# A change to a kernel

A Trainium2 kernel in Tile. Each change is traced through the code before it is run; then its result is given, and at the end why.

## The inputs

From the reference program:

~~~python
kernel_name = 'mk_conv_seq_d1_conv_nchw384_a830e4'
def setup_inputs(seed: int = 0):
    np.random.seed(seed)
    _w = jnp.asarray
    def _rec_inputs():
        import jax
        import jax.numpy as jnp
        _gk = jax.random.key(seed)
        x = -0.0005058 + 1 * jax.random.normal(jax.random.fold_in(_gk, 1), (4, 384, 48, 48), jnp.float32)
        return x
    x = _rec_inputs()
    def _L0_conv_setup():
        import jax, jax.numpy as jnp
        import numpy as np
        from jax import lax
        DIM = 384
        NUM_HEADS = 8
        HEAD_DIM = DIM // NUM_HEADS
        KS = 7
        LN_EPS = 1e-06
        BN_EPS = 1e-05
        def _layernorm(t, g, b):
            mu = jnp.mean(t, axis=-1, keepdims=True)
            var = jnp.mean(jnp.square(t - mu), axis=-1, keepdims=True)
            return (t - mu) * lax.rsqrt(var + LN_EPS) * g + b
        key = jax.random.key(seed)
        ks = jax.random.split(key, 8)
        B, C, H, W = (4, DIM, 48, 48)
        x = jax.random.normal(ks[0], (B, C, H, W), dtype=jnp.float32)
        conv_w = jax.random.normal(ks[1], (C, 1, KS, KS), dtype=jnp.float32) * (1.0 / KS)
        bn_gamma = jnp.ones((C,), jnp.float32)
        bn_beta = jnp.zeros((C,), jnp.float32)
        bn_mean = jnp.zeros((C,), jnp.float32)
        bn_var = jnp.ones((C,), jnp.float32)
        ln_gamma = jnp.ones((C,), jnp.float32)
        ln_beta = jnp.zeros((C,), jnp.float32)
        qkv_w = jax.random.normal(ks[2], (3 * C, C), dtype=jnp.float32) * C ** (-0.5)
        qkv_b = jnp.zeros((3 * C,), jnp.float32)
        proj_w = jax.random.normal(ks[3], (C, C), dtype=jnp.float32) * C ** (-0.5)
        proj_b = jnp.zeros((C,), jnp.float32)
        return dict(x=x, conv_w=conv_w, bn_gamma=bn_gamma, bn_beta=bn_beta, bn_mean=bn_mean, bn_var=bn_var, ln_gamma=ln_gamma, ln_beta=ln_beta, qkv_w=qkv_w, qkv_b=qkv_b, proj_w=proj_w, proj_b=proj_b)
    _L0_conv_all = _L0_conv_setup()
    _L0_conv_in = {k: v for k, v in _L0_conv_all.items() if k in ('conv_w', 'bn_gamma', 'bn_beta', 'bn_mean', 'bn_var', 'ln_gamma', 'ln_beta', 'qkv_w', 'qkv_b', 'proj_w', 'proj_b', )}
    del _L0_conv_all
    return {
        "x": x,
        "L0_conv_conv_w": _L0_conv_in["conv_w"],
        "L0_conv_bn_gamma": _L0_conv_in["bn_gamma"],
        "L0_conv_bn_beta": _L0_conv_in["bn_beta"],
        "L0_conv_bn_mean": _L0_conv_in["bn_mean"],
        "L0_conv_bn_var": _L0_conv_in["bn_var"],
        "L0_conv_ln_gamma": _L0_conv_in["ln_gamma"],
        "L0_conv_ln_beta": _L0_conv_in["ln_beta"],
        "L0_conv_qkv_w": _L0_conv_in["qkv_w"],
        "L0_conv_qkv_b": _L0_conv_in["qkv_b"],
        "L0_conv_proj_w": _L0_conv_in["proj_w"],
        "L0_conv_proj_b": _L0_conv_in["proj_b"],
    }
~~~

## The kernel

This version passes the check below. Parts that the changes do not touch are left out, as marked.

~~~python
from collections import deque
from contextlib import ExitStack
from itertools import chain, cycle
import concourse.bass as bass
import concourse.tile as tile
from concourse import mybir
from concourse.masks import make_identity
from concourse._compat import with_exitstack
F32 = mybir.dt.float32
AF = mybir.ActivationFunctionType
ALU = mybir.AluOpType
AX = mybir.AxisListType
P = 128
NH = 8
HD = 48
KS = 7
LN_EPS = 1e-6
BN_EPS = 1e-5
SAFE = 1e15
RG = 8
BATCH = 6
# ... lines 22 to 28 stand in the diff
    tails = a[288:384].rearrange("(h c r) f -> h r c f", h=2, c=3)
    return [(0, heads[0]), (48, tails[0]), (64, heads[1]), (112, tails[1])]
@with_exitstack
def unshifted_pass(
    ctx: ExitStack,
    tc: tile.TileContext,
    x: bass.AP,
    conv_w: bass.AP,
    bn: bass.AP,
    ln: bass.AP,
    ln_pair: bass.AP,
    qk_b: bass.AP,
    v_b: bass.AP,
    qkv_wT: bass.AP,
    proj_wT: bass.AP,
    proj_b: bass.AP,
    out: bass.AP,
    inside: bass.AP,
    judge,
):
    nc = tc.nc
    B, C, N = x.shape
    W = 48
    H = N // W
    CC = C // P
    G = RG * W
    NG = N // G
    NB = G // P
    NP = NH // 2
    KB = N // P
    SCALE = float(HD) ** -0.5
    HA = HD + 1
    NT = B * NG
    PAD = KS // 2
    const = ctx.enter_context(tc.tile_pool(name="const", bufs=1))
# ... lines 64 to 78 stand in the diff
        for p0, piece in segments(src):
            by = tails if tails and p0 % 64 else queue
            by.dma_start(out=dst[p0 : p0 + piece.shape[0]], in_=piece)
    xn = {}
    def load_x(b, g):
        t = big.tile([P, CC, G], F32, tag=f"xn{g}", name=f"xn{b}_{g}")
        load_packed(t, x[b, :, g * G : (g + 1) * G])
        xn[b, g] = t
    slabs = {}
    def load_slab(b, g, tails=None):
        first, end = max(0, g * RG - PAD), min(H, (g + 1) * RG + PAD)
        t = work.tile([P, CC, (RG + 2 * PAD) * W], F32, tag="slab", name=f"slab{b}_{g}")
        load_packed(t[:, :, 0 : (end - first) * W], x[b, :, first * W : end * W], tails=tails)
        slabs[b, g] = (t, first, end)
    loads = ExitStack()
    loads.enter_context(
# ... lines 95 to 98 left out
    natural = const.tile([P, CC, T0 + 3], F32, tag="natural", name="natural")
    norms = const.tile([P, 6, CC], F32, tag="norms", name="norms")
    vec = const.tile([P, CC, T0 + 3], F32, tag="vec", name="vec")
    cw, shift, gain, beta = vec[:, :, 0:T0], vec[:, :, T0], vec[:, :, T0 + 1], vec[:, :, T0 + 2]
    inv = const.tile([P, CC], F32, tag="inv", name="inv")
    neg_half = const.tile([P, CC], F32, tag="neg_half", name="neg_half")
    qk_vec = const.tile([P, 2, CC], F32, tag="qk_vec", name="qk_vec")
    vbp = const.tile([P, CC, 1], F32, tag="vbp", name="vbp")
    pb = const.tile([P, CC], F32, tag="pb", name="pb")
    ident = const.tile([P, P], F32, tag="ident", name="ident")
    mean_w = const.tile([P, P], F32, tag="mean_w", name="mean_w")
    eps = const.tile([P, 1], F32, tag="eps", name="eps")
    nc.gpsimd.memset(neg_half, -0.5)
    make_identity(nc, ident)
    nc.gpsimd.memset(mean_w, 1.0 / C)
# ... lines 114 to 116 left out
    taps_in = big.tile([P, CC, T0], F32, tag="kt0", name="taps_in")
    nc.scalar.dma_start(out=taps_in, in_=conv_w)
    load_slab(0, 0)
    load_x(0, 0)
    nc.gpsimd.tensor_scalar_add(inv, norms[:, 3], BN_EPS)
    nc.gpsimd.tensor_tensor(inv, inv, neg_half, ALU.pow)
    nc.vector.tensor_copy(natural[:, :, T0 + 1 :], norms[:, 4:6].rearrange("p v c -> p c v"))
    nc.vector.tensor_mul(inv, inv, norms[:, 0])
    nc.vector.tensor_mul(natural[:, :, T0], norms[:, 2], inv)
    nc.vector.tensor_sub(natural[:, :, T0], norms[:, 1], natural[:, :, T0])
    for c in range(CC):
        nc.vector.tensor_scalar(
            natural[:, c, 0:T0], taps_in[:, c], inv[:, c : c + 1], None, ALU.mult
        )
    queues = cycle((nc.gpsimd, nc.scalar, nc.gpsimd))
    for c in range(CC):
        for r, n, first in ((0, HD, 0), (64, HD, 1), (48, 16, 6), (112, 16, 7)):
            head = first + 2 * c if first < 6 else first
            ch = head * HD + (16 * c if first >= 6 else 0)
            while n:
                part = min(n, P - ch % P)
                next(queues).dma_start(
                    out=vec[r : r + part, c, :],
                    in_=natural[ch % P : ch % P + part, ch // P, :],
                )
                r, n, ch = r + part, n - part, ch + part
    w_qk = const.tile([P, CC, 2, CC, P], F32, tag="w_qk", name="w_qk")
# ... lines 144 to 150 stand in the diff
    ]
    load_packed(w_v, qkv_wT[:, 2 * C :])
    load_packed(staged[1], qkv_wT[:, C : 2 * C])
    load_packed(staged[0], qkv_wT[:, 0:C])
    load_x(0, 1)
    for g in range(2, NG):
        load_x(0, g)
    with nc.allow_non_contiguous_dma(reason="a few vectors, once"):
        for j in range(2):
# ... lines 160 to 166 left out
    nc.gpsimd.dma_start(out=pb, in_=proj_b)
    load_packed(w_o, proj_wT)
# ... lines 169 to 171 left out
    def window(slab, a, g, first, end, c, tap):
        dy, dx = tap // KS - PAD, tap % KS - PAD
        r0, r1 = max(g * RG, -dy), min((g + 1) * RG, H - dy)
        c0, c1 = max(0, -dx), min(W, W - dx)
        if r0 >= r1:
            return None
        img = slab[:, c, : (end - first) * W].rearrange("p (h w) -> p h w", w=W)
        a = a.rearrange("p (h w) -> p h w", w=W)
        return (
            img[:, r0 + dy - first : r1 + dy - first, c0 + dx : c1 + dx],
            a[:, r0 - g * RG : r1 - g * RG, c0:c1],
        )
    def conv_ops(t):
        b, g = divmod(t, NG)
        if t + 1 < NT:
            load_slab(*divmod(t + 1, NG))
        slab, first, end = slabs[b, g]
        acc = work.tile([P, CC, G], F32, tag="acc", name=f"acc{t}", bufs=3)
# ... lines 190 to 192 left out
        for i, tap in enumerate(taps):
            for c in range(CC) if t or i >= PE_TAPS else range(1, CC):
                part = window(slab, acc[:, c, :], g, first, end, c, tap)
                if not part:
                    continue
                src, dst = part
                weight = cw[:, c, tap : tap + 1]
                if tap == taps[0]:
                    nc.vector.tensor_scalar(
                        dst, src, weight, shift[:, c : c + 1], ALU.mult, ALU.add
                    )
                else:
                    nc.vector.scalar_tensor_tensor(dst, src, weight, dst, ALU.mult, ALU.add)
                yield
    def diagonal(i):
        return diagonals[i // 6].rearrange("p i f -> p (i f)")[:, i % 6 * P : i % 6 * P + P]
# ... lines 209 to 220 stand in the diff
    def norm_slots(t):
        return (6, 9) if t else (8, 10)
# ... lines 223 to 237 stand in the diff
            time -= {(5, 1): 2.3, (6, 1): 2.2, (7, 1): 2.3, (9, 0): 0.4, (10, 0): 4.5}.get(
                (s, half), 0.0
            )
        return max(0.3, time)
    def spare_at_keys(g, h):
        time = 4.6 - {0: 0.6, 4: 1.2}.get(h, 0.0)
        if g < NG - X_LATER:
            time -= {0: 2.3, 2: 2.2, 4: 2.3}.get(h, 0.0)
        if 0 < g <= NG - X_LATER:
            time -= {1: 0.4, 3: 2.6}.get(h, 0.0)
        return time - {(1, 1): 2.7, (2, 1): 1.4}.get((g, h), 0.0)
    points, room = [], []
    for t in range(NT):
# ... lines 251 to 253 left out
        points += [("slot", t, s, h) for s in range(NSLOT) for h in range(2)]
        room += [spare(t, s, h) for s in range(NSLOT) for h in range(2)]
    each = CC * KS * KS
    due = [
        (points.index(("slot", t - 1, norm_slots(t - 1)[0], 0)), t * each) for t in range(1, NT)
    ]
    share = {}
    def plan(done):
        done = float(done)
        given = round(done)
        for i, point in enumerate(points):
            ahead = [(sum(room[i:end]), n - done) for end, n in due if end > i]
            rate = max((n / time for time, n in ahead[: 2 * NG]), default=0.0)
# ... lines 267 to 269 left out
    def convolve(*point):
        for _ in range(share[point]):
            next(stream)
    few = G // 32
    def spread(s):
        return s.rearrange("p (k i) -> p k i", i=1).to_broadcast([P, few, 32])
    class Norm:
        def __init__(self, src):
            self.src = src
# ... lines 279 to 284 stand in the diff
        def sum(self):
            self.add(self.src)
# ... lines 287 to 296 stand in the diff
        def root(self):
            y, u = self.buf[:, 1, :], self.buf[:, 2, :]
            nc.scalar.activation(u, self.m, AF.Ln, bias=eps)
            nc.scalar.activation(y, u, AF.Exp, scale=-0.5)
            nc.scalar.activation(u, y, AF.Square)
        def newton(self):
            y, u = self.buf[:, 1, :], self.buf[:, 2, :]
            nc.vector.scalar_tensor_tensor(u, self.m, eps, u, ALU.add, ALU.mult)
            nc.vector.scalar_tensor_tensor(u, u, -1.0, y, ALU.add, ALU.mult)
            nc.vector.scalar_tensor_tensor(y, u, -0.5, y, ALU.mult, ALU.add)
            return over_chunks(y)
        def out(self):
            part = work.tile([P, few], F32, tag="part", name="part")
            parts = dram.tile([32, 4, few], F32, tag="parts", name="parts")
            self.four = work.tile([P, 4 * few], F32, tag="four", name="four")
            nc.vector.transpose(self.buf[:, 1, :], self.buf[:, 0, :])
            nc.vector.tensor_reduce(
                part, self.buf[:, 1, :].rearrange("p (k i) -> p k i", i=32), AX.X, ALU.add
            )
            nc.sync.dma_start(out=parts.rearrange("i q k -> q i k"), in_=part)
            nc.sync.dma_start(
                out=self.four,
                in_=parts.rearrange("i q k -> i (q k)")
                .rearrange("(o i) f -> o i f", o=1)
                .to_broadcast([4, 32, 4 * few]),
            )
        def few_in(self):
            self.v = work.tile([P, few], F32, tag="few", name="few")
            nc.vector.tensor_reduce(
                self.v, self.four.rearrange("p (q k) -> p k q", k=few), AX.X, ALU.add
            )
        def few_centre(self):
            self.few_in()
            m = self.buf[:, 2, :]
            nc.vector.transpose(m, spread(self.v))
            nc.vector.scalar_tensor_tensor(
                self.src, over_chunks(m), -1.0 / C, self.src, ALU.mult, ALU.add
            )
        def few_variance(self):
            self.few_in()
            nc.vector.tensor_scalar(self.v, self.v, 1.0 / C, LN_EPS, ALU.mult, ALU.add)
        def few_root(self):
            self.y = work.tile([P, few], F32, tag="few_y", name="few_y")
            self.u = work.tile([P, few], F32, tag="few_u", name="few_u")
            nc.scalar.activation(self.u, self.v, AF.Ln)
            nc.scalar.activation(self.y, self.u, AF.Exp, scale=-0.5)
            nc.scalar.activation(self.u, self.y, AF.Square)
        def few_newton(self):
            u, y = self.u, self.y
            nc.vector.tensor_mul(u, u, self.v)
            nc.vector.scalar_tensor_tensor(u, u, -1.0, y, ALU.add, ALU.mult)
            nc.vector.scalar_tensor_tensor(y, u, -0.5, y, ALU.mult, ALU.add)
            nc.vector.transpose(self.buf[:, 2, :], spread(y))
            return over_chunks(self.buf[:, 2, :])
        def scale(self, rs):
            nc.vector.tensor_mul(self.src, self.src, rs)
    def project(dst, weights, src, n=G):
        for c in range(CC):
            nc.tensor.matmul(dst, lhsT=weights(c), rhs=src(c), start=c == 0, stop=c == CC - 1)
    def gather_tails(dst, src):
        for c in range(CC):
            for r in (0, 64):
                nc.sync.dma_start(
                    out=dst[r + 16 * c : r + 16 * c + 16], in_=src[r + HD : r + 64, c, :]
                )
    keys, values = {}, {}
    def from_x(b, g, before=None, ao=None):
# ... lines 364 to 372 stand in the diff
                r[:, :C],
                lambda c: src[:, c, blk * P : (blk + 1) * P],
                lambda c: w_v[:, c, :],
            )
            yield
            nc.scalar.copy(v[:, blk, :, 0:HD], r[:, :C].rearrange("p (h d) -> p h d", d=HD))
            yield
        def key(u, r):
            project(r[:, :G], lambda c: w_qk[:, c, 1, u, :], lambda c: src[:, c, :])
            yield
# ... lines 383 to 385 left out
            if u == CC - 1:
                gather_tails(k3, k)
            yield
        def query(u, r):
            project(r[:, :G], lambda c: w_qk[:, c, 0, u, :], lambda c: src[:, c, :])
            queries_of_group.append(r)
            yield
            if u == CC - 1:
                for i, q in enumerate(queries_of_group):
                    nc.scalar.activation(
                        src[:, i, :], q[:, :G], AF.Identity, bias=qkb[:, 0, i : i + 1]
                    )
            yield
        def output(co, r):
            project(r[:, :G], lambda c: w_o[:, c, co * P : (co + 1) * P], lambda c: ao[:, c, :])
            yield
            finish(before, co, r[:, :G])
            yield
        todo = [(value, i) for i in range(NB)] + [(key, i) for i in range(CC)]
        todo += [(query, i) for i in range(CC)]
# ... lines 406 to 412 stand in the diff
                next(step)
            yield
# ... lines 415 to 423 stand in the diff
                lambda c: staged[i][:, c, :] if i < 2 else w_v[:, c, :],
            )
    def rows_out(some):
        row = work.tile([P, C, CC], F32, tag="rb", name="row", bufs=1)
        row = row.rearrange("p c n -> p (c n)")[0:1, 0 : C * len(some)]
        row = row.rearrange("o (c n) -> o c n", n=len(some))
        for j, i in enumerate(some):
            nc.scalar.copy(row[:, :, j], rows[i])
        bias = dram.tile([C, len(some)], F32, tag=f"bias{some[0]}", name="bias", bufs=1)
        columns = const.tile(
            [P, CC, len(some)], F32, tag=f"columns{some[0]}", name=f"columns{some[0]}"
        )
        nc.scalar.dma_start(out=bias.rearrange("(o c) i -> o c i", o=1), in_=row)
        with nc.allow_non_contiguous_dma(reason="a few vectors, once"):
# ... lines 438 to 444 left out
        tails = staged[i][:, c, 288:384].rearrange("p (h u r) -> p h u r", h=2, r=16)
        for h in range(2):
            w = w_qk[:, c, i, :, 64 * h : 64 * h + 64]
            nc.scalar.mul(w[:, :, 0:HD], heads[:, :, h, :], gain[:, c : c + 1])
            nc.scalar.mul(w[:, :, HD:64], tails[:, h, :, :], gain[:, c : c + 1])
    def key_bias(columns):
        nc.vector.tensor_add(qkb[:, 1, :], qk_vec[:, 1, :], columns[:, :, 0])
        nc.vector.tensor_add(vbp, vbp, columns[:, :, 1:2])
    def query_bias(columns):
# ... lines 454 to 467 stand in the diff
        nc.vector.tensor_mul(acc, acc, rs)
    def query_end(t):
        acc = accs.pop(t)
        q = xn[divmod(t, NG)]
        q3 = work.tile([P, G], F32, tag="qt", name=f"qt{t}")
        queries[t] = q, q3
        for c in range(CC):
            nc.vector.scalar_tensor_tensor(
# ... lines 476 to 488 stand in the diff
            den = dram.tile([NH, G], F32, tag="den", name=f"den{t}")
# ... lines 490 to 546 stand in the diff
        residuals[t] = xr
    held = {}
    def hold(t):
# ... lines 550 to 563 stand in the diff
        nc.vector.scalar_tensor_tensor(
            xr[:, co, :], m, pb[:, co : co + 1], xr[:, co, :], ALU.add, ALU.add
        )
# ... lines 567 to 608 stand in the diff
        nonlocal n_first
        n_first += n
        for _ in range(n):
# ... lines 612 to 618 stand in the diff
    norm = Norm(xn[0, 0])
    norm.mean_of(norm.src)
    first_products(1)
    shift_rows((2, 1))
    convolve_first(4)
    norm.centre()
    norm.squares()
    columns = rows_out((1, 2))
    convolve_first(4)
    norm.mean_of(norm.buf)
    norm.root()
# ... lines 630 to 634 left out
    norm.scale(norm.newton())
    for c in range(CC):
        scale_rows(1, c)
    for g in range(NG):
        last = g == NG - 1
        making = from_x(0, g)
        next(making)
        if g == 0:
            scale_rows(0, 0)
        convolve_first(10 if last else 4)
        if g == 0:
            add_products()
        norm = Norm(accs[0] if last else xn[0, g + 1])
        norm.sum()
        if g == 0:
            key_bias(columns)
        if last:
            next(making)
        norm.mean()
        convolve_first(3)
        norm.centre()
        norm.squares()
        next(making)
# ... lines 658 to 661 left out
        norm.sum_squares()
        norm.mean()
        norm.root()
        next(making)
        if g == 0:
            query_bias(columns_q)
        next(making)
        next(making, None)
        convolve_first(5 if last else 13)
        if last:
            local_end(0, norm.newton())
            query_end(0)
        else:
            norm.scale(norm.newton())
    plan(n_first - (each - PE_TAPS))
# ... lines 677 to 684 stand in the diff
                before = t - NG + gk
                load_residual(before)
                making = from_x(b, gk, before, ao if gk < NG - 1 else outputs[before][0])
                new = X_LATER + gk if X_LATER + gk < NG else None
                old = norms_x.get(gk - 1)
                next(making)
                convolve("kv", t, gk, 0)
                if new is not None:
                    norms_x[gk] = Norm(xn[b, new])
                    norms_x[gk].sum()
                    norms_x[gk].out()
                next(making)
# ... lines 697 to 699 left out
                if gk == 1:
                    query_end(t)
                    rb = divide(t - 1)
                if gk == 2:
                    last_ao = outputs[t - 1][0]
                    nc.vector.tensor_mul(last_ao, last_ao, rb)
                convolve("kv", t, gk, 1)
                next(making)
                convolve("kv", t, gk, 2)
                if new is not None:
                    norms_x[gk].few_centre()
                    norms_x[gk].squares()
                next(making)
                convolve("kv", t, gk, 3)
                if old:
                    old.scale(old.few_newton())
                next(making)
                convolve("kv", t, gk, 4)
                if new is not None:
                    norms_x[gk].sum_squares()
                    norms_x[gk].out()
                next(making)
                if gk < NG - 2:
                    ao = fetch(before + 1)
        following = t + 1 < NT
        next_image = b + 1 < B
# ... lines 726 to 756 stand in the diff
                local_end(t + 1, norm.few_newton() if t else norm.newton())
# ... lines 758 to 766 stand in the diff
                norm.few_variance()
            convolve("slot", t, s, 0)
# ... lines 769 to 779 stand in the diff
                norm.few_root() if t else norm.root()
            if s == first and t == 0:
                norm.centre()
            convolve("slot", t, s, 1)
            if coming and s == X_SLOTS[0]:
# ... lines 785 to 798 stand in the diff
                norm_x.out()
            if coming and s == X_SLOTS[0] + 1:
                norm_x.sum_squares()
                norm_x.out()
            if following and s == first - 1:
                norm = Norm(accs[t + 1])
                norm.sum()
                if t:
                    norm.out()
            if following and s == first + 1:
# ... lines 809 to 852 stand in the diff
    with tc.tile_pool(name="keep", bufs=1) as keep:
        inside = keep.tile([P, few], F32, tag="inside", name="inside")
        outside = keep.tile([P, few], F32, tag="outside", name="outside")
        ones = keep.tile([P, 1], F32, tag="ones_col", name="ones_col")
        total = keep.tile([1, 1], F32, tag="total", name="total")
        flag = keep.tile([1, 1], mybir.dt.int32, tag="flag", name="flag")
        counts = []
        nc.vector.memset(inside, 1.0)
        nc.vector.memset(ones, 1.0)
        def count(m):
            nc.vector.tensor_scalar(outside, inside, 0.5, None, ALU.is_lt)
            counts.append(m[0:1, :few])
            nc.tensor.matmul(counts[0], lhsT=ones, rhs=outside, start=True, stop=True)
        def decide():
            nc.vector.tensor_reduce(total, counts[0], AX.X, ALU.add)
            nc.vector.tensor_copy(flag, total)
        unshifted_pass(tc, *args, inside, (count, decide))
# ... lines 870 to 873 left out
def shifted_pass(
    ctx: ExitStack,
    tc: tile.TileContext,
    x: bass.AP,
    conv_w: bass.AP,
    bn: bass.AP,
    ln: bass.AP,
    ln_pair: bass.AP,
    qk_b: bass.AP,
    v_b: bass.AP,
    qkv_wT: bass.AP,
    proj_wT: bass.AP,
    proj_b: bass.AP,
    out: bass.AP,
):
    nc = tc.nc
    B, C, N = x.shape
    W = 48
    H = N // W
    CC = C // P
    G = RG * W
    NG = N // G
    NB = G // P
    NP = NH // 2
    KB = N // P
    SCALE = float(HD) ** -0.5
    HA = HD + 1
    KP = 64 + HA
    const = ctx.enter_context(tc.tile_pool(name="const", bufs=1))
    work = ctx.enter_context(tc.tile_pool(name="work", bufs=2))
    kv = ctx.enter_context(tc.tile_pool(name="kv", bufs=NG + 1))
    ps_s = ctx.enter_context(tc.tile_pool(name="ps_s", bufs=2, space=bass.MemoryType.PSUM))
    ps_o = ctx.enter_context(tc.tile_pool(name="ps_o", bufs=1, space=bass.MemoryType.PSUM))
    ps_m = ctx.enter_context(tc.tile_pool(name="ps_m", bufs=3, space=bass.MemoryType.PSUM))
    def psum():
        return ps_m.tile([P, 512], F32, tag="m", name="pm")
    x_tiles = {}
    def load_x(b):
        t = const.tile([P, CC, N], F32, tag="x", name=f"x{b}")
        for c in range(CC):
            nc.sync.dma_start(out=t[:, c, :], in_=x[b, c * P : (c + 1) * P, :])
        x_tiles[b] = t
    load_x(0)
    ident = const.tile([P, P], F32, tag="ident", name="ident")
# ... lines 918 to 927 left out
    pb = load("pb", proj_b, [P, CC])
# ... lines 929 to 943 left out
    w_o = const.tile([P, CC, C], F32, tag="w_o", name="w_o")
    nc.gpsimd.memset(w_qk, 0.0)
    for c in range(CC):
        rows = qkv_wT[c * P : (c + 1) * P, :]
# ... lines 948 to 954 left out
    inv = const.tile([P, CC], F32, tag="inv", name="inv")
    shift = const.tile([P, CC], F32, tag="shift", name="shift")
# ... lines 957 to 968 left out
        for blk in range(NB):
# ... lines 970 to 974 left out
        for blk in range(NB):
# ... lines 976 to 982 left out
        for blk in range(NB):
# ... lines 984 to 992 left out
    def x_normalized(b, g):
        xs = x_tiles[b]
        kept = {}
        def dst(xt, blk):
# ... lines 997 to 1002 left out
        for c in range(CC):
# ... lines 1004 to 1008 left out
            nc.scalar.activation(
# ... lines 1010 to 1013 left out
                scale=ln_sb[:, 0, c : c + 1],
# ... lines 1015 to 1028 left out
    keys, values = {}, {}
# ... lines 1030 to 1037 left out
        for blk in range(NB):
# ... lines 1039 to 1053 left out
        keys[b, g], values[b, g] = k, v
    taps = sorted(range(KS * KS), key=lambda t: t != KS * KS // 2)
    queries, residuals = {}, {}
    def q_part(b, g):
        xs = x_tiles[b]
        xr = work.tile([P, CC, G], F32, tag="xr", name=f"xr{b}_{g}")
# ... lines 1060 to 1062 left out
        for c in range(CC):
            img = xs[:, c, :].rearrange("p (h w) -> p h w", w=W)
            a = acc[:, c, :].rearrange("p (h w) -> p h w", w=W)
            for t in taps:
# ... lines 1067 to 1071 left out
                src = img[:, r0 + dy : r1 + dy, c0 + dx : c1 + dx]
                dst = a[:, r0 - g * RG : r1 - g * RG, c0:c1]
# ... lines 1074 to 1107 left out
    def max_part(b, g, p):
        q = queries[b, g][p]
        part = work.tile([P, 2 * NB, NG], F32, tag="part", name="part")
        for blk in range(NB):
# ... lines 1112 to 1126 left out
        nc.vector.tensor_reduce(neg, part, AX.X, ALU.max, negate=True)
# ... lines 1128 to 1138 left out
    outputs = {}
    def pair_output(b, g, p, osb):
        if p == 0:
            outputs[b, g] = work.tile([P, NB, NH, HD], F32, tag="ao", name="ao", bufs=1)
        ao = outputs[b, g]
        tp = psum()
        ot = tp[:, :G].rearrange("p (t h d) -> p t h d", t=NB, h=2)
        for blk in range(NB):
# ... lines 1147 to 1151 left out
        rden = work.tile([P, NB, 2, 1], F32, tag="rden", name="rden")
# ... lines 1153 to 1159 left out
    def group_output(b, g):
        ao = outputs.pop((b, g))
        xr = residuals.pop((b, g))
# ... lines 1163 to 1173 left out
        for co in range(CC):
# ... lines 1175 to 1192 left out
        for _ in range(n):
# ... lines 1194 to 1201 left out
    def finish():
        while behind:
            advance(1)
    def attention(b, g, p, ahead, units):
# ... lines 1206 to 1209 left out
        def weigh(kb, pt):
            for j in range(2):
                r = 64 * j
                nc.tensor.matmul(
                    o[r : r + HA, :G],
                    lhsT=values[b, kb // NB][:, kb % NB, 2 * p + j, :],
                    rhs=pt[:, j, :],
                    start=kb == 0,
                    stop=kb == KB - 1,
                )
        last = None
        for kb in range(KB):
            s = ps_s.tile([P, 2, 512], F32, tag="s", name="s")
            blk = kb % NB
# ... lines 1224 to 1232 left out
            pt = work.tile([P, 2, G], F32, tag="pt", name="pt", bufs=3)
# ... lines 1234 to 1238 left out
            last = (kb, pt)
# ... lines 1240 to 1254 left out
        for _ in max_part(b, 0, 0):
# ... lines 1256 to 1278 left out
def kernel(**inputs):
# ... lines 1280 to 1283 left out
    B, C, H, W = x.shape
# ... lines 1285 to 1306 left out
    for name, a in laid.items():
        a = np.ascontiguousarray(a)
        arrays[f"in_{name}_dram"] = a
        args.append(
            nc.dram_tensor(
# ... lines 1312 to 1314 left out
    args.append(nc.dram_tensor("out_0_dram", (B, C, H * W), F32, kind="ExternalOutput").ap())
# ... lines 1316 to 1319 left out
~~~

## The check

Each version is built for the chip and then run in the instruction-level simulator with its race detector on. The run must end, and the outputs must be finite and agree with the reference within bounds. A version can fail by a data race, a semaphore race, a deadlock, NaN or inf, wrong values, a read of memory that it has not written, or a refusal by the build. The simulator fills memory that was never written with NaN and refuses most reads of bytes that still belong to an earlier tile. Tile gives a tile its slot at its first write; tiles of one tag take their slots in the order in which the code first writes them, while other ready work may be reordered; a deadlock over slots is found when the kernel is built.

## Change 1, to the kernel above

~~~diff
--- before.py
+++ after.py
@@ -22,7 +22,8 @@
 NSLOT = 12
 X_SLOTS = 4, 7
 X_LATER = 3
-OUT_SLOTS = 5, 8, 10
+OUT_SLOT = 4
+LAG = 2
 PE_TAPS = 10
 def segments(a: bass.AP):
     heads = a[0:288].rearrange("(c h d) f -> h d c f", c=3, h=2)
@@ -64,15 +65,17 @@
     big = ctx.enter_context(tc.tile_pool(name="big", bufs=1))
     work = ctx.enter_context(tc.tile_pool(name="work", bufs=2))
     dram = ctx.enter_context(tc.tile_pool(name="dram", bufs=2, space=bass.MemoryType.DRAM))
-    ps_r = ctx.enter_context(tc.tile_pool(name="ps_r", bufs=3, space=bass.MemoryType.PSUM))
-    ps_o = ctx.enter_context(tc.tile_pool(name="ps_o", bufs=1, space=bass.MemoryType.PSUM))
-    ps_m = ctx.enter_context(tc.tile_pool(name="ps_m", bufs=1, space=bass.MemoryType.PSUM))
+    ps_r = ctx.enter_context(tc.tile_pool(name="ps_r", bufs=2, space=bass.MemoryType.PSUM))
+    ps_o = ctx.enter_context(tc.tile_pool(name="ps_o", bufs=2, space=bass.MemoryType.PSUM))
     engines = {mybir.EngineType.PE, mybir.EngineType.DVE, mybir.EngineType.Activation}
     ctx.enter_context(tc.manual_schedule(engines=engines))
     def ring():
         return ps_r.tile([P, 2, 512], F32, tag="r", name="r")
-    def bank():
-        return ps_m.tile([P, 512], F32, tag="m", name="m")
+    def accumulator():
+        return ps_o.tile([P, 2, 512], F32, tag="o", name="o")
+    either = cycle((accumulator, ring))
+    def two_banks():
+        return next(either)()
     def over_chunks(a):
         return a.rearrange("p (o g) -> p o g", o=1).to_broadcast([P, CC, G])
     def load_packed(dst, src, queue=nc.sync, tails=None):
@@ -144,7 +147,7 @@
     w_v = const.tile([P, CC, C], F32, tag="w_v", name="w_v")
     w_o = const.tile([P, CC, C], F32, tag="w_o", name="w_o")
     diagonals = [
-        work.tile([P, 2, C], F32, tag="pt", name="pt", bufs=9) for _ in range(-(-PE_TAPS // 6))
+        work.tile([P, 2, C], F32, tag="pt", name="pt", bufs=5) for _ in range(-(-PE_TAPS // 6))
     ]
     staged = [
         big.tile([P, CC, C], F32, tag=f"k{NG - 1 - i}", name=f"staged{i}") for i in range(2)
@@ -209,12 +212,13 @@
     def make_diagonals():
         for i, tap in enumerate(taps[:PE_TAPS]):
             nc.scalar.mul(diagonal(i), ident, cw[:, 0, tap : tap + 1])
+    first_sum = accumulator()[:, 0, :G]
     coming_products = deque(enumerate(taps[:PE_TAPS]))
     def first_products(n):
         slab, first, end = slabs[0, 0]
         for _ in range(n):
             i, tap = coming_products.popleft()
-            src, part = window(slab, sums[:, :G], 0, first, end, 0, tap)
+            src, part = window(slab, first_sum, 0, first, end, 0, tap)
             nc.tensor.matmul(
                 part, lhsT=diagonal(i), rhs=src, start=i == 0, stop=i == PE_TAPS - 1
             )
@@ -223,15 +227,13 @@
     def spare(t, s, half):
         b, g = divmod(t, NG)
         first, second = norm_slots(t)
-        time = 4.0
+        time = 3.8 - (0.7 if s % 3 == 0 and half else 0.0)
         if b + 1 < B and g >= X_LATER:
             time -= {(3, 1): 2.3, (4, 1): 2.2, (5, 1): 2.3, (7, 0): 0.4, (8, 0): 2.6}.get(
                 (s, half), 0.0
             )
         if g:
             time -= {(2, 0): 0.7, (4, 1): 1.4}.get((s, half), 0.0)
-            if b == B - 1 and s in OUT_SLOTS:
-                time += -0.6 if half else 2.1
         if t == 0:
             time -= {(7, 1): 1.1, (8, 1): 1.4, (9, 1): 1.1, (11, 0): 5.0}.get((s, half), 0.0)
         elif t + 1 < NT:
@@ -279,6 +281,11 @@
             self.buf = work.tile([P, CC, G], F32, tag="sq", name="sq")
         def squares(self):
             nc.scalar.activation(self.buf, self.src, AF.Square)
+        def square_jobs(self):
+            for c in range(CC):
+                yield lambda c=c: nc.scalar.activation(
+                    self.buf[:, c, :], self.src[:, c, :], AF.Square
+                )
         def add(self, src):
             nc.vector.tensor_add(self.buf[:, 0, :], src[:, 0, :], src[:, 1, :])
             nc.vector.tensor_add(self.buf[:, 0, :], self.buf[:, 0, :], src[:, 2, :])
@@ -287,10 +294,15 @@
         def sum_squares(self):
             self.add(self.buf)
         def mean(self):
-            self.m = bank()[:, :G]
+            self.m = two_banks()[:, 0, :G]
             nc.tensor.matmul(self.m, lhsT=mean_w, rhs=self.buf[:, 0, :], start=True, stop=True)
+        def mean_kept(self):
+            m = ring()[:, 0, :G]
+            nc.tensor.matmul(m, lhsT=mean_w, rhs=self.buf[:, 0, :], start=True, stop=True)
+            self.m = self.buf[:, 0, :]
+            nc.scalar.copy(self.m, m)
         def mean_of(self, src):
-            self.m = bank()[:, :G]
+            self.m = two_banks()[:, 0, :G]
             project(self.m, lambda c: mean_w, lambda c: src[:, c, :])
         def centre(self):
             nc.vector.tensor_sub(self.src, self.src, over_chunks(self.m))
@@ -364,9 +376,11 @@
         src = xn[b, g]
         k = big.tile([P, CC, G], F32, tag=f"k{g}", name=f"k{b}_{g}")
         k3 = big.tile([P, G], F32, tag=f"kt{g}", name=f"kt{b}_{g}")
-        v = big.tile([P, NB, NH, HA], F32, tag=f"v{g}", name=f"v{b}_{g}")
-        keys[b, g], values[b, g] = (k, k3), v
+        flat = big.tile([P, NB * NH * HA + 64 - HA], F32, tag=f"v{g}", name=f"v{b}_{g}")
+        v = flat[:, 0 : NB * NH * HA].rearrange("p (t h d) -> p t h d", t=NB, h=NH)
+        keys[b, g], values[b, g] = (k, k3), flat
         nc.gpsimd.memset(v[:, :, :, HD:HA], 1.0)
+        nc.gpsimd.memset(flat[:, NB * NH * HA :], 0.0)
         queries_of_group = []
         def value(blk, r):
             project(
@@ -406,7 +420,7 @@
         if ao is not None:
             todo += [(output, i) for i in range(CC)]
         while todo:
-            r = ring()
+            r = two_banks()
             steps = [f(i, r[:, j, :]) for j, (f, i) in enumerate(todo[:2])]
             todo = todo[2:]
             for step in steps + steps:
@@ -415,9 +429,9 @@
     qkb = const.tile([P, 2, CC], F32, tag="qkb", name="qkb")
     rows = [None] * CC
     def shift_rows(some):
-        r = ring() if len(some) > 1 else None
+        r = two_banks()
         for j, i in enumerate(some):
-            rows[i] = bank()[0:1, :C] if r is None else r[0:1, j, :C]
+            rows[i] = r[0:1, j, :C]
             project(
                 rows[i],
                 lambda c: beta[:, c : c + 1],
@@ -454,14 +468,16 @@
         nc.vector.tensor_add(qkb[:, 0, :], qk_vec[:, 0, :], columns[:, :, 0])
         nc.vector.tensor_add(qkb[:, 0, :], qkb[:, 0, :], beta)
     def output_bias():
-        m = bank()
+        m = ring()[:, 0, 0:CC]
         for co in range(CC):
             project(
                 m[:, co : co + 1],
                 lambda c: w_o[:, c, co * P : (co + 1) * P],
                 lambda c: vbp[:, c, :],
             )
-        nc.vector.tensor_add(pb, pb, m[:, 0:CC])
+        added = const.tile([P, CC], F32, tag="inv", name="added")
+        nc.scalar.copy(added, m)
+        nc.vector.tensor_add(pb, pb, added)
     queries = {}
     def local_end(t, rs):
         acc = accs[t]
@@ -476,13 +492,12 @@
                 q[:, c, :], acc[:, c, :], gain[:, c : c + 1], q[:, c, :], ALU.mult, ALU.add
             )
         gather_tails(q3, q)
-    sums = ps_o.tile([P, 512], F32, tag="o", name="o")
     outputs = {}
     ended = []
-    def pair_end():
+    def pair_out():
         if not ended:
             return
-        t, p = ended.pop()
+        t, p, sums = ended[0]
         if p == 0:
             ao = work.tile([P, CC, G], F32, tag="ao", name=f"ao{t}")
             ao3 = work.tile([P, G], F32, tag="aot", name=f"aot{t}", bufs=1)
@@ -490,57 +505,46 @@
             outputs[t] = ao, ao3, den
         ao, ao3, den = outputs[t]
         dst = ao[:, p, :] if p < CC else ao3
-        final = t == NT - 1
-        if final and p == 0:
-            nc.gpsimd.memset(ao, 0.0)
-            nc.gpsimd.memset(ao3, 0.0)
+        nc.scalar.copy(dst[0 : 64 + HA], sums[0 : 64 + HA, 0, :G])
+    def pair_add():
+        if not ended:
+            return
+        t, p, sums = ended.pop()
+        ao, ao3, den = outputs[t]
+        dst = (ao[:, p, :] if p < CC else ao3)[0 : 64 + HA]
+        nc.vector.tensor_add(dst, sums[0 : 64 + HA, 1, :G], dst)
         for j in range(2):
             r = 64 * j
-            if final and j:
-                nc.vector.tensor_copy(dst[r : r + HA], sums[r : r + HA, :G])
-            else:
-                nc.scalar.copy(dst[r : r + HA], sums[r : r + HA, :G])
             nc.sync.dma_start(out=den[2 * p + j : 2 * p + j + 1], in_=dst[r + HD : r + HA])
-        if p == NP - 1 and not final:
+        if p == NP - 1:
             for c in range(CC):
                 for r in (0, 64):
                     nc.sync.dma_start(
                         out=ao[r + HD : r + 64, c, :], in_=ao3[r + 16 * c : r + 16 * c + 16]
                     )
-    def reciprocals(t, h0, h1):
+    def divide(t):
         few = NH * G // P
-        n = (h1 - h0) * G // few
-        rd = work.tile([P, few], F32, tag="rd", name="rd")[0:n]
-        nc.sync.dma_start(
-            out=rd, in_=outputs[t][2][h0:h1].rearrange("h (k f) -> (h k) f", f=few)
-        )
+        rd = work.tile([P, few], F32, tag="rd", name="rd")
+        rb = work.tile([P, CC, G], F32, tag="rb", name="rb", bufs=1)
+        rden = dram.tile([NH, G], F32, tag="rden", name=f"rden{t}")
+        nc.sync.dma_start(out=rd, in_=outputs[t][2].rearrange("h (k f) -> (h k) f", f=few))
         nc.vector.reciprocal(rd, rd)
         for bound, op in ((SAFE, ALU.is_le), (1 / SAFE, ALU.is_ge)):
-            nc.vector.scalar_tensor_tensor(inside[0:n], rd, bound, inside[0:n], op, ALU.mult)
-        return rd
-    def divide(t, n=NH):
-        rb = work.tile([P, CC, G], F32, tag="rb", name="rb", bufs=1)
-        rden = dram.tile([NH, G], F32, tag="rden", name=f"rden{t}")
-        if n < NH:
-            nc.gpsimd.memset(rb, 0.0)
-        rd = reciprocals(t, 0, n)
-        nc.sync.dma_start(
-            out=rden[0:n].rearrange("h (k f) -> (h k) f", f=NH * G // P), in_=rd
-        )
+            nc.vector.scalar_tensor_tensor(inside, rd, bound, inside, op, ALU.mult)
+        nc.sync.dma_start(out=rden.rearrange("h (k f) -> (h k) f", f=few), in_=rd)
         heads = rden[0:6].rearrange("(c h) n -> h c n", h=2)
         for j in range(2):
             r = 64 * j
+            last = rden[6 + j : 7 + j].rearrange("o (x n) -> o x n", x=1)
             nc.sync.dma_start(
                 out=rb[r : r + HD], in_=heads[j : j + 1].to_broadcast([HD, CC, G])
             )
-            if n == NH:
-                last = rden[6 + j : 7 + j].rearrange("o (x n) -> o x n", x=1)
-                nc.sync.dma_start(out=rb[r + HD : r + 64], in_=last.to_broadcast([16, CC, G]))
+            nc.sync.dma_start(out=rb[r + HD : r + 64], in_=last.to_broadcast([16, CC, G]))
         return rb
     residuals = {}
     def load_residual(t):
         b, g = divmod(t, NG)
-        xr = work.tile([P, CC, G], F32, tag="xr", name=f"xr{t}", bufs=1)
+        xr = work.tile([P, CC, G], F32, tag="xr", name=f"xr{t}")
         nc.sync.dma_start(
             out=xr, in_=x[b, :, g * G : (g + 1) * G].rearrange("(c p) n -> p c n", p=P)
         )
@@ -550,14 +554,9 @@
         held[t] = dram.tile([P, CC, G], F32, tag=f"held{t % NG}", name=f"held{t}", bufs=1)
         nc.sync.dma_start(out=held[t], in_=outputs[t][0])
     def fetch(t):
-        ao = work.tile([P, CC, G], F32, tag="af", name=f"af{t}", bufs=1)
+        ao = work.tile([P, CC, G], F32, tag="af", name=f"af{t}")
         nc.sync.dma_start(out=ao, in_=held[t])
         return ao
-    def output_step(t, co):
-        ao = outputs[t][0]
-        m = bank()
-        project(m[:, :G], lambda c: w_o[:, c, co * P : (co + 1) * P], lambda c: ao[:, c, :])
-        finish(t, co, m[:, :G])
     def finish(t, co, m):
         b, g = divmod(t, NG)
         xr = residuals[t]
@@ -567,42 +566,60 @@
         nc.sync.dma_start(
             out=out[b, co * P : (co + 1) * P, g * G : (g + 1) * G], in_=xr[:, co, :]
         )
-    weighing = []
-    def scores(t, s):
-        b = t // NG
-        p, k0 = s // (KB // BATCH), s % (KB // BATCH) * BATCH
+    halves = [slice(64 * i, 64 * i + 64) for i in range(2)]
+    jobs = deque()
+    weighing = deque()
+    sums = None
+    def score(t, p, kb):
         q, q3 = queries[t]
-        batch = []
-        for kb in range(k0, k0 + BATCH):
-            k, k3 = keys[b, kb // NB]
-            blk = kb % NB
-            r = ring()
+        k, k3 = keys[t // NG, kb // NB]
+        blk = kb % NB
+        r = ring()
+        for j in range(2):
+            rows = slice(64 * j, 64 * j + HD)
+            kk, qq = (k[rows, p, :], q[rows, p, :]) if p < CC else (k3[rows], q3[rows])
+            for h in halves:
+                nc.tensor.matmul(
+                    r[h, j, :G],
+                    lhsT=kk[:, blk * P + h.start : blk * P + h.stop],
+                    rhs=qq,
+                    start=True,
+                    stop=True,
+                )
+        pt = work.tile([P, 2, G], F32, tag="pt", name="pt", bufs=5)
+        nc.scalar.activation(pt, r[:, :, :G], AF.Exp, scale=SCALE)
+        weighing.append((t, p, kb, pt))
+        if jobs:
+            jobs.popleft()()
+    def weigh():
+        nonlocal sums
+        t, p, kb, pt = weighing.popleft()
+        if kb == 0:
+            sums = accumulator()
+        for i, h in enumerate(halves):
             for j in range(2):
-                rows = slice(64 * j, 64 * j + HD)
-                kk, qq = (k[rows, p, :], q[rows, p, :]) if p < CC else (k3[rows], q3[rows])
+                first = (kb % NB * NH + 2 * p + j) * HA
                 nc.tensor.matmul(
-                    r[:, j, :G], lhsT=kk[:, blk * P : (blk + 1) * P], rhs=qq, start=True, stop=True
-                )
-            pt = work.tile([P, 2, G], F32, tag="pt", name="pt", bufs=9)
-            nc.scalar.activation(pt, r[:, :, :G], AF.Exp, scale=SCALE)
-            batch.append((kb, pt))
-            if kb == k0 + BATCH // 2 - 1:
-                pair_end()
-        weighing.append((t, p, batch))
-    def weigh():
-        t, p, batch = weighing.pop(0)
-        for kb, pt in batch:
-            for j in range(2):
-                r = 64 * j
-                nc.tensor.matmul(
-                    sums[r : r + HA, :G],
-                    lhsT=values[t // NG, kb // NB][:, kb % NB, 2 * p + j, :],
-                    rhs=pt[:, j, :],
+                    sums[halves[j], i, :G],
+                    lhsT=values[t // NG, kb // NB][h, first : first + 64],
+                    rhs=pt[h, j, :],
                     start=kb == 0,
                     stop=kb == KB - 1,
                 )
-        if batch[-1][0] == KB - 1:
-            ended.append((t, p))
+        if kb == KB - 1:
+            ended.append((t, p, sums))
+    def attend(t, s, half):
+        p, k0 = s // (KB // BATCH), s % (KB // BATCH) * BATCH
+        n = BATCH // 2
+        for kb in range(k0 + n * half, k0 + n * half + n):
+            score(t, p, kb)
+            if len(weighing) > LAG:
+                weigh()
+    def rest():
+        while weighing:
+            weigh()
+        while jobs:
+            jobs.popleft()()
     stream = chain(*(conv_ops(t) for t in range(NT)))
     n_first = 0
     def convolve_first(n):
@@ -612,7 +629,7 @@
             next(stream)
     def add_products():
         a = accs[0][:, 0, :]
-        nc.vector.scalar_tensor_tensor(a, sums[:, :G], shift[:, 0:1], a, ALU.add, ALU.add)
+        nc.vector.scalar_tensor_tensor(a, first_sum, shift[:, 0:1], a, ALU.add, ALU.add)
     make_diagonals()
     first_products(3)
     convolve_first(2)
@@ -677,8 +694,9 @@
     for t in range(NT):
         b, g = divmod(t, NG)
         if g == 0 and b:
-            weigh()
-            pair_end()
+            rest()
+            pair_out()
+            pair_add()
             load_x(b, NG - 1)
             norms_x = {}
             for gk in range(NG):
@@ -726,31 +744,20 @@
         coming = next_image and g >= X_LATER
         first, second = norm_slots(t)
         for s in range(NSLOT):
-            scores(t, s)
+            attend(t, s, 0)
+            if s % (KB // BATCH) == 0:
+                pair_out()
             if s == 2 and g:
                 rb = divide(t - 1)
-            if s == 0 and g and not next_image:
-                load_residual(t - 1)
             if s == 0 and coming:
                 load_x(b + 1, g - X_LATER)
-            if s == 0 and not following:
-                ending = big.tile([P, CC, G], F32, tag="xn0", name="ending")
-                nc.gpsimd.memset(ending[:, 0, :], 0.0)
-                for j in range(2):
-                    r = 64 * j
-                    nc.sync.dma_start(
-                        out=ending[r : r + HD, 0, :], in_=proj_wT[(6 + j) * HD : (7 + j) * HD]
-                    )
-                    nc.gpsimd.tensor_copy(
-                        ending[:, 1, r : r + 64], ident[:, r + HD : r + HA].to_broadcast([P, 64])
-                    )
-            if s == NSLOT - 1 and not following:
-                load_residual(t)
-                rb = divide(t, 6)
-            if s == NSLOT - 4 and next_image and g == NG - 1:
+            if s == NSLOT - 4 and g == NG - 1:
                 ao = fetch(t - g)
-                for later in range(X_LATER, NG - 1):
-                    load_x(b + 1, later)
+                if next_image:
+                    for later in range(X_LATER, NG - 1):
+                        load_x(b + 1, later)
+                else:
+                    load_residual(t - g)
             if coming and s == X_SLOTS[1] + 1:
                 norm_x.scale(norm_x.few_newton())
             if following and s == second + 1:
@@ -758,9 +765,9 @@
                 if g < NG - 1:
                     query_end(t + 1)
             if coming and s == X_SLOTS[0] + 1:
-                norm_x.squares()
+                jobs.extend(norm_x.square_jobs())
             if following and s == first + 1:
-                norm.squares()
+                jobs.extend(norm.square_jobs())
             if coming and s == X_SLOTS[1]:
                 norm_x.few_variance()
             if t and following and s == second:
@@ -769,11 +776,10 @@
             if t == 0 and s == CC:
                 output_bias()
             if t == 0 and s in (first, second):
-                norm.mean()
-            if s in OUT_SLOTS and g and not next_image:
-                output_step(t - 1, OUT_SLOTS.index(s))
-            if weighing[0][0] != t or s:
-                weigh()
+                norm.mean_kept()
+            attend(t, s, 1)
+            if s % (KB // BATCH) == 0:
+                pair_add()
             if coming and s == X_SLOTS[1]:
                 norm_x.few_root()
             if following and s == second:
@@ -785,14 +791,10 @@
                 norm_x.few_centre()
             if t and following and s == first:
                 norm.few_centre()
-            if s == OUT_SLOTS[0] - 1 and g:
+            if s == OUT_SLOT and g:
                 ao = outputs[t - 1][0]
                 nc.vector.tensor_mul(ao, ao, rb)
-                if next_image:
-                    hold(t - 1)
-            if s == NSLOT - 1 and not following:
-                ao = outputs[t][0]
-                nc.vector.tensor_mul(ao, ao, rb)
+                hold(t - 1)
             if coming and s == X_SLOTS[0] - 1:
                 norm_x = Norm(xn[b + 1, g - X_LATER])
                 norm_x.sum()
@@ -809,44 +811,30 @@
                 norm.sum_squares()
                 if t:
                     norm.out()
-    weigh()
-    pair_end()
-    ao, ao3, _ = outputs[NT - 1]
-    r, r2 = ring(), ring()
-    parts = r[:, 0, :G], r[:, 1, :G], r2[:, 0, :G]
-    def first_six(co):
-        for c in range(CC):
-            nc.tensor.matmul(
-                parts[co],
-                lhsT=w_o[:, c, co * P : (co + 1) * P],
-                rhs=ao[:, c, :],
-                start=c == 0,
-                stop=False,
-            )
-    def last_two(co):
-        nc.tensor.matmul(
-            parts[co],
-            lhsT=ending[:, 0, co * P : (co + 1) * P],
-            rhs=ao3,
-            start=False,
-            stop=True,
-        )
-    first_six(0)
-    m = bank()
-    nc.tensor.matmul(m[:, :G], lhsT=ending[:, 1, 0:P], rhs=ao3, start=True, stop=True)
-    first_six(1)
-    first_six(2)
-    nc.vector.reciprocal(ending[:, 2, :], m[:, :G])
-    nc.vector.tensor_mul(ao3, ao3, ending[:, 2, :])
-    reciprocals(NT - 1, 6, NH)
-    last_two(0)
-    judge[0](bank())
-    last_two(1)
-    last_two(2)
-    finish(NT - 1, 0, parts[0])
-    judge[1]()
-    finish(NT - 1, 1, parts[1])
-    finish(NT - 1, 2, parts[2])
+    rest()
+    pair_out()
+    pair_add()
+    for before in range(NT - NG, NT):
+        last = before == NT - 1
+        if last:
+            ao = outputs[before][0]
+            nc.vector.tensor_mul(ao, ao, rb)
+        else:
+            load_residual(before + 1)
+        for co in range(CC):
+            if co % 2 == 0:
+                r = two_banks()
+            m = r[:, co % 2, :G]
+            project(m, lambda c: w_o[:, c, co * P : (co + 1) * P], lambda c: ao[:, c, :])
+            finish(before, co, m)
+        if before + 2 < NT:
+            ao = fetch(before + 1)
+        if before == NT - NG:
+            rb = divide(NT - 1)
+        if before == NT - NG + 1:
+            judge[0](two_banks()[:, 0, :])
+        if before == NT - NG + 2:
+            judge[1]()
 def conv_attention(tc: tile.TileContext, *args):
     nc = tc.nc
     few = NH * RG * 48 // P
~~~

### Trace

1. Hunks in order.
   - Constants: `OUT_SLOTS` goes; `OUT_SLOT = 4` and `LAG = 2` come.
   - PSUM: `ps_r` 3 to 2 slots of two banks, `ps_o` 2 slots of two banks, `ps_m` and `bank` gone; `two_banks` alternates the pools.
   - `pt` 9 to 5 slots.
   - `first_sum` takes over from `sums` in `first_products` and `add_products`.
   - `spare` numbers.
   - `Norm`: `square_jobs`, `mean_kept`, means from `two_banks`.
   - `from_x`: value tile `flat` of 1191 columns.
   - `shift_rows`, `output_bias` (new `added`, tag `inv`).
   - `pair_end` split into `pair_out` and `pair_add`; `reciprocals` folded into `divide`; `xr` and `af` two slots; `output_step` gone.
   - `score`, `weigh`, `attend`, `rest` in 64-row tiles, with `jobs`.
   - Slot loop and a new final loop over six groups.

2. Space. PSUM: 2·2 + 2·2 = 8 banks, exactly the eight that the Trainium skill's PSUM page gives. SBUF per partition: `pt` loses 4·3072 = 12288 bytes, `xr` and `af` gain 4608 each, six `flat` tiles gain 60 each before padding. The total shrinks.

3. Slots during the preamble. `first_sum` takes one `o` slot at the first product and keeps it until `add_products`. Does a later accumulator starve? `mean_of` takes o, `shift_rows((2, 1))` takes r, the second `mean_of` takes o. The first mean is last read by `norm.centre()`, written earlier than the second `mean_of`, so one free `o` slot suffices. Slots come from a free pool, not a strict rotation. If the left-out lines 630 to 634 make one more `two_banks` call, the next is o again, for the first tile of `from_x`; the previous mean is last read in `norm.newton()`, which stands before. Closed as far as printed.

4. Group loop, g = 0. The 9 units make five tiles a to e. Order: a, mean m1, b, mean m2, c, d, e, then `newton` reads m2. The query tile d stays live until e's query step copies both. With alternation, m2 and d are in one pool, or m2 and e with d in the other: never three in one pool. For the last group the order is a, b, m1, c, m2, d, e: m2 and e share a pool, d is in the other. The next group's a follows the releases in program order.

5. Scores. For kb, j selects rows 64j to 64j+47 and bank j of the ring tile, and `h` selects the output half. Could two row tiles meet in one bank, which the skill's PSUM page names as a collision? Row tile j writes only `r[h, j, :G]`, so no. Operands start at 0 or 64 on both sides. The output partition within the half equals the key's index in its block, matching `values`.

6. Weighing. Output `sums[halves[j], i, :G]`, operands at rows 64i: row tile i writes only bank i. `start=kb == 0` clears the bank in the two quadrants of half j; four (i, j) groups are four disjoint bank/quadrant sets, so none clears another's bits.

7. The 64-wide weights. `first` peaks at (2·8+7)·49 = 1127, and 1127+64 = 1191, the width of `flat`. Columns 49 to 63 of a head are the next head's values; who writes them? `value` copies all blocks, the `HD:HA` memset fills the ones, and the last 15 are memset to 0. All of `from_x` is exhausted before `attend`. No unwritten read.

8. Pair edges, trip s = 3 of a t. Pending: kb 16, 17 of pair 0. Score 0 triggers weigh 16; score 1 triggers weigh 17 and `ended.append`; score 2 triggers weigh 0 of pair 1, taking the second `o` slot. Then `pair_out`, three more scores, `pair_add`. Two `o` tiles are live, within two slots; pair 2 asks for one at s = 6, after `pair_add`. In attention the mean and bias use `ring()`, so no third accumulator appears. `weighing` holds at most 3 `pt` tiles of 5.

9. `pair_out` copies rows 0 to 112 of bank 0, and `pair_add` adds bank 1 with a single PSUM input. Both halves wrote all 128 rows of both banks. Are rows 113 to 127 of `ao` read unwritten? At p = 3 the tail copies write `ao[48:64]` and `ao[112:128]` for each c, from `ao3` rows 0 to 47 and 64 to 111, all written. The denominators at rows 48 and 112 are sent out earlier in program order and Tile orders the overwrite after that read. Only after that is all of `ao` multiplied.

10. Lifetimes. `ao` of t is first written at s = 3, that of t-1 ends with `hold` at s = 4: two slots. `aot` has one slot; its first write is at p = 3, at s = 0 of the next t, when its predecessor's tail reads are long written. `rb` is released at s = 4, at gk = 2 in the key phase, or in the final loop's last iteration.

11. Jobs emitted late. For `norm`, s = first+1 queues three squares before `attend(t, s, 1)`, whose three scores pop three; `sum_squares` is at the slot's end. `norm_x` does so at s = 5, `norm` at 7 or 9, so six never queue together. Closed by the loop `for kb in range(k0 + n * half, ...)` with n = 3.

12. `mean_kept` overwrites `buf[:, 0, :]`, the matmul's own operand; the copy reads the product, so it follows. `centre` then reads SBUF, squares rewrite `buf` afterwards, and at s = 10 the second mean stays in row 0 while `root` uses rows 1 and 2. `newton` finds `m` intact.

13. `output_bias`: three successive one-column groups share a bank, each finished before the next starts, so clearing bits loses no partial sum. `added` reuses the slot of `inv`, whose printed uses end in the weight folding.

14. Key phase. `rest()`, `pair_out()` and `pair_add()` come before the new `flat` tiles, so the old values' readers precede. Twelve units make six tiles for six `next(making)`. Holds exist for groups t-6 to t-2; the sixth uses `outputs`.

15. Final loop. At t = 23, s = 8, `fetch(18)` and `load_residual(18)`. Iterations 18 to 21 fetch 19 to 22; `hold` now ran for 18 to 22 since its `next_image` test is gone. Iteration 23 uses `outputs[23]` times `rb` from `divide(23)` at 18. `xr`: before and before+1, two slots. `judge[0]` at 19 follows that `divide`, so `inside` is complete; its PSUM tile is read at 20, leaving one slot of that pool for the others, each finished by `finish` before the next. Residual 23 is loaded at 22. Every output group is written.

16. `spare` only moves convolution counts; `plan` still raises the rate to meet each `due`, which lies before `Norm(accs[t + 1])`.

17. Weighing. No printed line fails. The riskiest access is the wide value slice with its junk rows 49 to 63; it closes on the zeroed tail of `flat` and on the tail copies into `ao`. Next is accumulator pressure, closed by the two `o` slots and by `pair_add` before pair 2's kb 0. The residual doubt lies in the left-out preamble lines. The forecast is a pass.

Verdict before the run: it passes the check (chance of passing: 83 in 100).

### Result

The version passed the check. It also gave the right result on a Trainium2 chip.

## Why change 1 passed

A near version read memory that it had not written, or went out of bounds:

~~~text
RuntimeError: Attempt to read data for psum tensor o_914 (id: 51) accessed memory that's potentially conflicting with
  - o_835 (line 75, id: 44)
~~~

From that version to this one:

~~~diff
--- before.py
+++ after.py
@@ -377,7 +377,9 @@
         k = big.tile([P, CC, G], F32, tag=f"k{g}", name=f"k{b}_{g}")
         k3 = big.tile([P, G], F32, tag=f"kt{g}", name=f"kt{b}_{g}")
-        v = big.tile([P, NB, NH, HA], F32, tag=f"v{g}", name=f"v{b}_{g}")
-        keys[b, g], values[b, g] = (k, k3), v
+        flat = big.tile([P, NB * NH * HA + 64 - HA], F32, tag=f"v{g}", name=f"v{b}_{g}")
+        v = flat[:, 0 : NB * NH * HA].rearrange("p (t h d) -> p t h d", t=NB, h=NH)
+        keys[b, g], values[b, g] = (k, k3), flat
         nc.gpsimd.memset(v[:, :, :, HD:HA], 1.0)
+        nc.gpsimd.memset(flat[:, NB * NH * HA :], 0.0)
         queries_of_group = []
         def value(blk, r):
@@ -597,8 +599,8 @@
         for i, h in enumerate(halves):
             for j in range(2):
-                r = 64 * j
+                first = (kb % NB * NH + 2 * p + j) * HA
                 nc.tensor.matmul(
-                    sums[r : r + HA, i, :G],
-                    lhsT=values[t // NG, kb // NB][h, kb % NB, 2 * p + j, :],
+                    sums[halves[j], i, :G],
+                    lhsT=values[t // NG, kb // NB][h, first : first + 64],
                     rhs=pt[h, j, :],
                     start=kb == 0,
~~~

The version could most easily have broken in `pair_out`. `nc.scalar.copy(dst[0 : 64 + HA], sums[0 : 64 + HA, 0, :G])` reads rows 0 to 112 in one span, including rows 49 to 63, where neither head's 49 useful rows lie. What keeps it right is `sums[halves[j], i, :G]` with `lhsT=values[t // NG, kb // NB][h, first : first + 64]`: each head writes 64 rows, so both banks are filled from 0 to 127. The padded `flat` makes the last slice legal: first is at most 1127, the end 1191, and its 15 extra columns are memset to zero.

The near version wrote `sums[r : r + HA, i, :G]`, rows 0 to 48 and 64 to 112. The `o` tiles share two slots, so rows 49 to 63 still belonged to an earlier `o` tile. Its message says that a read of `o_914` conflicts with `o_835`; the reader is likely `pair_out`, with `pair_add` reading the same span of bank 1. The deciding rule, that most reads of bytes still owned by an earlier tile are refused, comes from the check and the message.

In the near version those rows reach `ao` only to be replaced by the tail copies, and in `ao3` only `pair_add` reads them, lane by lane back into the same rows, and no printed line carries them further, so harm on a chip is unlikely; not run.

The trace in hindsight. The forecast was right. Step 9 decided it: "Both halves wrote all 128 rows of both banks" is what the near version lacks, and steps 6 and 7 supply its premises. Recounted: 3·8·49 + 15 = 1191; 12288 bytes saved against 9216 + 360 added; at the pair edge kb 16 and 17 pending and two `o` tiles live; six `next(making)` for twelve units. Step 3 rested partly on left-out preamble lines, and step 16 on a `plan` whose share computation is left out. The pass settles the residual doubt over preamble slots for this build; the run on the chip gave the right result. The trace named no second fault."}

To carry over. When one copy or add reads a PSUM accumulator across the gap between two heads, check that the matmuls into that same tile write every row of the span, and that widened weight slices end in initialised columns.
